# A change to a kernel

A Trainium2 kernel in Tile. Each change is traced through the code before it is run; then its result is given, and at the end why.

## The inputs

From the reference program:

~~~python
kernel_name = 'mk_gnn_resnorm_d1_gnn_r8_bc10ac'
def setup_inputs(seed: int=0):
    np.random.seed(seed)
    _w = jnp.asarray
    def _rec_inputs():
        import jax
        import jax.numpy as jnp
        _gk = jax.random.key(seed)
        x = -0.0008691 + 1 * jax.random.normal(jax.random.fold_in(_gk, 1), (6250, 128), jnp.float32)
        src = jax.random.randint(jax.random.fold_in(_gk, 2), (100000,), 0, 6250, jnp.int32)
        dst = jax.random.randint(jax.random.fold_in(_gk, 3), (100000,), 0, 6250, jnp.int32)
        _o = jnp.argsort(dst, stable=True)
        src = src[_o]
        dst = dst[_o]
        edge_type_2 = jax.random.randint(jax.random.fold_in(_gk, 12), (100000,), 0, 2, jnp.int32)
        return (x, src, dst, edge_type_2)
    x, src, dst, edge_type_2 = _rec_inputs()
    def _L0_gnn_setup():
        import jax, jax.numpy as jnp
        import numpy as np
        IN_DIM = 128
        OUT_DIM = 128
        N_NODES = 1250
        N_EDGES = 80000
        key = jax.random.key(seed)
        ks = jax.random.split(key, 9)
        X = jax.random.normal(ks[0], (N_NODES, IN_DIM), dtype=jnp.float32)
        edge_index = jax.random.randint(ks[1], (2, N_EDGES), 0, N_NODES, dtype=jnp.int64)
        edge_types = jax.random.randint(ks[2], (N_EDGES,), 0, 2, dtype=jnp.int64)
        s = 1.0 / np.sqrt(IN_DIM)
        W_data = jax.random.uniform(ks[3], (OUT_DIM, IN_DIM), minval=-s, maxval=s, dtype=jnp.float32)
        b_data = jax.random.uniform(ks[4], (OUT_DIM,), minval=-s, maxval=s, dtype=jnp.float32)
        W_control = jax.random.uniform(ks[5], (OUT_DIM, IN_DIM), minval=-s, maxval=s, dtype=jnp.float32)
        b_control = jax.random.uniform(ks[6], (OUT_DIM,), minval=-s, maxval=s, dtype=jnp.float32)
        W_self = jax.random.uniform(ks[7], (OUT_DIM, IN_DIM), minval=-s, maxval=s, dtype=jnp.float32)
        b_self = jax.random.uniform(ks[8], (OUT_DIM,), minval=-s, maxval=s, dtype=jnp.float32)
        return {'X': X, 'edge_index': edge_index, 'edge_types': edge_types, 'W_data': W_data, 'b_data': b_data, 'W_control': W_control, 'b_control': b_control, 'W_self': W_self, 'b_self': b_self}
    _L0_gnn_all = _L0_gnn_setup()
    _L0_gnn_in = {k: v for k, v in _L0_gnn_all.items() if k in ('W_data', 'b_data', 'W_control', 'b_control', 'W_self', 'b_self')}
    del _L0_gnn_all
    return {'x': x, 'src': src, 'dst': dst, 'edge_type_2': edge_type_2, 'L0_gnn_W_data': _L0_gnn_in['W_data'], 'L0_gnn_b_data': _L0_gnn_in['b_data'], 'L0_gnn_W_control': _L0_gnn_in['W_control'], 'L0_gnn_b_control': _L0_gnn_in['b_control'], 'L0_gnn_W_self': _L0_gnn_in['W_self'], 'L0_gnn_b_self': _L0_gnn_in['b_self']}
~~~

## The kernel

This version passes the check below. Parts that the changes do not touch are left out, as marked.

~~~python
from contextlib import ExitStack
from math import prod
import concourse.bass as bass
import concourse.tile as tile
from concourse import mybir
from concourse.bass import ds
from concourse.masks import make_identity
from concourse._compat import with_exitstack
F32 = mybir.dt.float32
BF16 = mybir.dt.bfloat16
I32 = mybir.dt.int32
AF = mybir.ActivationFunctionType
ALU = mybir.AluOpType
AX = mybir.AxisListType
SP = mybir.EngineType.SP
ACT = mybir.EngineType.Activation
PSUM = bass.MemoryType.PSUM
DRAM = bass.MemoryType.DRAM
P = 128
D = 128
D3 = 3 * D
N = 6250
E = 100000
NB = 49
NP = NB * P
EPS = 1e-05
BAD = 1e6
WN = 160
KT = 21
WIN = KT * P
GROUPS = [1, 2] + [4] * 8
NW = sum(GROUPS)
R = 32
W4 = WN - P
NT = 2 * NB
NS = 25
LIST = 64
EL = 6
BASE = 128.0
NGB = -(-(N - NW * WN) // P)
GT = [-(-(min(P, N - NW * WN - P * i) * 17) // P) + 1 for i in range(NGB)]
NBD = -(-(NW + NGB) // 16) * 16
RH = 4
RL = E // (125 * RH)
class Buf:
    def __init__(self, plan, pool, shape, dtype, name, bufs=1, room=None):
        self.pool, self.shape, self.dtype, self.name, self.bufs, self.room = (
            pool, shape, dtype, name, bufs, room)
        plan.rings.setdefault(name, []).append(self)
        self.users, self.keys, self.tile = [], {}, None
    @property
    def t(self):
        if self.tile is None:
            if self.room is None:
                self.tile = self.pool.tile(self.shape, self.dtype, name=self.name, bufs=self.bufs)
            else:
                p, *dims = self.shape
                t = self.pool.tile([p, self.room], self.dtype, name=self.name, bufs=self.bufs)
                names = "abcd"[: len(dims)]
                sizes = dict(zip(names, dims))
                self.tile = t[:, : prod(dims)].rearrange(
                    f"p ({' '.join(names)}) -> p {' '.join(names)}", **sizes)
        return self.tile
class Op:
    __slots__ = ("alts", "due", "lat", "deps", "after", "left", "ready", "start", "end", "out",
                 "index", "engine")
    def __init__(self, alts, due, lat):
        self.alts, self.due, self.lat = alts, due, lat
        self.deps, self.after, self.out = [], [], []
class Plan:
    SEM = 0.12
    OTHER = 0.5
    def __init__(self):
        self.ops, self.rings = [], {}
    def add(self, engine, dur, fn, due, r=(), w=(), lat=0.0):
        alts = engine if isinstance(engine, list) else [(engine, dur, fn)]
        op = Op(alts, due, lat)
        op.index = len(self.ops)
        self.ops.append(op)
        deps = set()
        for items, writes in ((r, False), (w, True)):
            for item in items:
                b, key = item if isinstance(item, tuple) else (item, None)
                for k, (ws, rs) in b.keys.items():
                    if key is None or k is None or k == key:
                        deps.update(ws)
                        if writes:
                            deps.update(rs)
                if writes and key is None:
                    b.keys = {}
                ws, rs = b.keys.setdefault(key, ([], []))
                if writes:
                    b.keys[key] = ([op], [])
                else:
                    rs.append(op)
                if not b.users or b.users[-1] is not op:
                    b.users.append(op)
        deps.discard(op)
        op.deps = list(deps)
        return op
    def since(self, op, engine):
        return op.ready + (0.0 if op.alts[0][0] == engine else self.OTHER)
    def run(self):
# ... lines 104 to 123 left out
        def offer(op):
            for e, _, _ in op.alts:
                lists.setdefault(e, []).append(op)
                free.setdefault(e, 0.0)
# ... lines 128 to 132 left out
        while len(order) < n:
# ... lines 134 to 144 left out
            if best is None:
                raise ValueError(self.stuck())
            t0, _, e, op = best
            dur, fn = next((d, f) for a, d, f in op.alts if a == e)
            op.start, op.end, op.engine = t0, t0 + dur, e
            free[e] = op.end
            for a, _, _ in op.alts:
                lists[a].remove(op)
            order.append((t0, len(order), op, fn))
            for o in op.out:
                if op in o.deps:
                    same = op.lat == 0 and all(a == e for a, _, _ in o.alts)
                    o.ready = max(o.ready, op.end + (0.0 if same else op.lat + self.SEM))
                    o.left -= 1
                if op in o.after:
                    o.ready = max(o.ready, op.start)
                    o.left -= 1
                if not o.left:
# ... lines 163 to 169 left out
        done = lambda o: o.left == -1 or hasattr(o, "start")
# ... lines 171 to 181 left out
def split(n, parts):
    return [n // parts + (i < n % parts) for i in range(parts)]
@with_exitstack
def kernel_body(ctx, tc, x, xt, edges, w, bias, out):
    nc = tc.nc
    const = ctx.enter_context(tc.tile_pool(name="const", bufs=1))
    total = const.tile([1, 1], I32, name="total")
    with ExitStack() as main:
        sums_over_windows(main, tc, x, xt, edges, w, bias, out, total)
    matched = nc.values_load(total[0:1, 0:1])
    with tc.If(matched != E), ExitStack() as rest:
        sums_over_all(rest, tc, x, xt, edges, w, bias, out)
def dve(cols, rate=1.04):
    return 0.07 + cols * rate / 1000
def act(cols):
    return 0.055 + cols / 1200
def sums_over_windows(ctx, tc, x, xt, edges, w, bias, out, total):
    nc = tc.nc
    V, A, G, T, S = nc.vector, nc.scalar, nc.gpsimd, nc.tensor, nc.sync
    dram = ctx.enter_context(tc.tile_pool(name="dram", bufs=1, space=DRAM))
    const = ctx.enter_context(tc.tile_pool(name="consts", bufs=1))
    work = ctx.enter_context(tc.tile_pool(name="work", bufs=2))
    ps = ctx.enter_context(tc.tile_pool(name="ps", bufs=1, space=PSUM))
    ctx.enter_context(tc.manual_schedule())
    plan = Plan()
    add = plan.add
    table = dram.tile([NT * P, D3], BF16, name="table")
    packed = dram.tile([len(GROUPS), 2, P, NT], BF16, name="packed")
    def B(pool, shape, dtype, name, bufs=1, room=None):
        return Buf(plan, pool, shape, dtype, name, bufs, room)
    def C(shape, dtype, name):
        return Buf(plan, const, shape, dtype, name, 1)
    T0 = 36.0
    TW = 13.0
    LAT = 0.15
    r0 = C([125, RH, 1], I32, "r0")
    add("SP", 0.1, lambda: S.dma_start(
        r0.t, edges.rearrange("(p h k) c -> p h (k c)", p=125, h=RH)[:, :, 1:2]), -10.0, w=[r0],
        lat=4.0)
    w_sb = C([D, D3], F32, "w_sb")
    b1 = C([1, D3], F32, "b1")
    add("ACT", 0.1, lambda: A.dma_start(w_sb.t, w), 0.0, [], [w_sb], lat=2.5)
    add("ACT", 0.1, lambda: A.dma_start(b1.t, bias), 0.0, [], [b1], lat=2.5)
    iota_f = C([P, P], F32, "iota_f")
    add("POOL", 0.4, lambda: G.iota(iota_f.t, pattern=[[1, P]], base=0, channel_multiplier=0,
                                    allow_small_or_imprecise_dtypes=True), 0.0, w=[iota_f])
    pid = C([P, 1], F32, "pid")
    add("POOL", 0.2, lambda: G.iota(pid.t, pattern=[[0, 1]], base=0, channel_multiplier=1,
                                    allow_small_or_imprecise_dtypes=True), 0.0, w=[pid])
    def vec(due, cols, fn, r, w, rate=1.04):
        return add("DVE", dve(cols, rate), fn, due, r, w)
    bound_f = C([P, NBD], F32, "bound_f")
# ... lines 234 to 253 left out
    iota1_b = C([P, WN], BF16, "iota1_b")
# ... lines 255 to 279 left out
    vec(1.5, P, lambda: V.tensor_scalar_mul(minus.t, ident.t, -1.0), [ident], [minus])
    wbase = C([P, NW], I32, "wbase")
    add("POOL", 0.2, lambda: G.iota(wbase.t, pattern=[[WN, NW]], base=-1, channel_multiplier=0),
        0.3, w=[wbase])
    one3 = C([P, P], BF16, "one3")
    vec(0.3, P, lambda: V.memset(one3.t, 0.0), [], [one3], 0.3)
    for i in range(3):
        vec(0.3, P, lambda i=i: V.memset(one3.t[R * i : R * i + 1, :], 1.0), [], [one3], 0.3)
    counts = C([P, len(GROUPS) + NGB], F32, "counts")
    low = lambda: B(ps, [P, 512], F32, "vt", 1)
    begun = C([125, RH, NBD], F32, "begun")
    r0f = C([125, RH], F32, "r0f")
    vec(0.3, 1, lambda: V.tensor_copy(r0f.t, r0.t[:, :, 0]), [r0], [r0f])
    sh0 = [125, RH, NBD]
    vec(0.3, RH * NBD, lambda: V.tensor_tensor(
        begun.t, bound_f.t[:125, None, :].to_broadcast(sh0), r0f.t[:, :, None].to_broadcast(sh0),
        op=ALU.is_gt), [r0f, bound_f], [begun])
    row_ps = low()
    def count_rows():
        for h in range(RH):
            T.matmul(row_ps.t[:NBD, 0:1], begun.t[:, h, :], ones.t[:125], start=h == 0,
                     stop=h == RH - 1)
# ... lines 302 to 311 left out
        in_offset=bass.IndirectOffsetOnAxis(ap=row_i.t[:, 0:1], axis=0)),
# ... lines 313 to 329 left out
    for a, b, top in tops:
        vec(0.9, b - a, lambda a=a, b=b, top=top: V.tensor_scalar_min(
            first.t[:, a:b], first_ps.t[:1, a:b], float(top)), [first_ps], [(first, a)])
    def load_edges(b, n, out_, due, buf, key, engine):
        def fn():
            eng, typ = (S, SP) if engine == "SP" else (A, ACT)
            if b:
                at = nc.values_load(
                    first.t[0:1, b : b + 1], engines=(typ,), min_val=0, max_val=E - n,
                    skip_runtime_bounds_check_because="it counts edges and is held to E - n")
                src = edges[ds(at, n), :]
            else:
                src = edges[:n, :]
            eng.dma_start(out_(), src.rearrange("(p k) c -> p k c", k=n // P))
        add(engine, 1.0 if b else 0.1, fn, due, [first] if b else [], [(buf, key)], lat=2.0)
    left = C([1, D3], F32, "left")
    mid = C([1, D3], BF16, "mid")
    brows = C([P, D3], BF16, "brows")
    vec(0.2, D3, lambda: V.memset(brows.t, 0.0), [], [brows], 0.3)
    add("ACT", 0.4, lambda: A.copy(brows.t[:1], b1.t), 0.5, [b1], [brows])
    vec(0.5, D3, lambda: V.tensor_sub(left.t, b1.t, brows.t[:1]), [b1, brows], [left])
    add("ACT", 0.4, lambda: A.copy(mid.t, left.t), 0.5, [left], [mid])
    vec(0.5, D3, lambda: V.tensor_sub(brows.t[2 * R : 2 * R + 1], left.t, mid.t), [left, mid],
        [(brows, 2)])
    add("ACT", 0.4, lambda: A.copy(brows.t[R : R + 1], mid.t), 0.6, [mid], [(brows, 1)])
    evict = lambda o, src, cols, due, r, w, lat=0.0: add(
        [("ACT", act(cols), lambda: A.copy(o(), src())),
         ("DVE", dve(cols), lambda: V.tensor_copy(o(), src()))], None, None, due, r, w, lat)
    copy = lambda o, src, cols, due, r, w: add(
        [("ACT", 0.1 + cols / 1000, lambda: A.copy(o(), src())),
         ("DVE", 0.11 + cols * 0.00104, lambda: V.tensor_copy(o(), src()))], None, None, due, r, w)
    m3 = C([P, NT, D3], BF16, "m3")
    tv = table.rearrange("(b p) c -> p b c", p=P)
    table_b = Buf(plan, None, None, None, "table_b")
    packed_b = Buf(plan, None, None, None, "packed_b")
    CH = 4
    XC = 4 * WN
    MS = 1.3
    DQ = 10
    chunks = {}
    m3_key = lambda g: [(m3, (min(g, NS - 1), i)) for i in range(3)]
    for q in range(NS):
        bs = range(2 * q, min(2 * q + 2, NB))
        nb = len(bs)
        c = 2 * q // CH
        due = 4.0 + MS * q
        if c not in chunks:
            n = min(CH, NB - c * CH) * P
            chunks[c] = xa = B(work, [D, n], F32, "xc", 3, XC)
            e = ("ACT", A) if c % 2 else ("SP", S)
            add(e[0], 0.1, lambda xa=xa, c=c, n=n, e=e: e[1].dma_start(
                xa.t, xt[:, c * CH * P : c * CH * P + n]), due - 4, [], [xa], lat=3.0)
        xa = chunks[c]
        mp = B(ps, [P, 512], F32, "g", 3)
        for i, b in enumerate(bs):
            def product(i=i, b=b, c=c, xa=xa, mp=mp, q=q):
                o = mp.t[:, 256 * i : 256 * i + 256]
                at = (b - c * CH) * P
                T.matmul(o, xa.t[:, at : at + P], w_sb.t[:, : 2 * D], start=i == 0, stop=False,
                         skip_group_check=True)
                T.matmul(o, one3.t, brows.t[:, : 2 * D], start=False, stop=q < DQ,
                         skip_group_check=True)
            add("PE", 0.58, product, due, [xa, w_sb, one3, brows], [mp])
        ts = slice(4 * q, 4 * q + 2 * nb)
        n = 2 * nb * D
        pv3 = lambda mp=mp, nb=nb: mp.t[:, : 2 * nb * D].rearrange("p (t f) -> p t f", f=D)
        mv3 = lambda i, ts=ts: m3.t[:, ts, i * D : (i + 1) * D]
        if q < DQ:
# ... lines 398 to 400 left out
            add("DVE", dve(n), lambda pv3=pv3, mv3=mv3, r1=r1: V.tensor_sub(r1.t, pv3(), mv3(0)),
                due + 1.2, [mp, (m3, (q, 0))], [r1])
            add("ACT", act(n), lambda mv3=mv3, r1=r1: A.copy(mv3(1), r1.t), due + 1.8, [r1],
                [(m3, (q, 1))])
            add("DVE", dve(n), lambda mv3=mv3, r1=r1: V.tensor_sub(mv3(2), r1.t, mv3(1)),
                due + 2.4, [r1, (m3, (q, 1))], [(m3, (q, 2))])
        for i in range(3 if q >= DQ else 0):
            d = due + 0.6 + 1.2 * i
            evict(lambda mv3=mv3, i=i: mv3(i), pv3, n, d, [mp], [(m3, (q, i))])
            if i < 2:
                def less_(mp=mp, ts=ts, i=i, nb=nb):
                    for h in range(nb):
                        T.matmul(mp.t[:, 256 * h : 256 * h + 256], minus.t,
                                 m3.t[:, ts.start + 2 * h : ts.start + 2 * h + 2,
                                      i * D : (i + 1) * D],
                                 start=False, stop=i == 1, skip_group_check=True)
                add("PE", 0.11 * nb, less_, d + 0.6, [minus, (m3, (q, i))], [mp])
        e = ("ACT", A) if q % 2 else ("SP", S)
        add(e[0], 0.1, lambda ts=ts, e=e: e[1].dma_start(tv[:, ts, :], m3.t[:, ts, :]), due + 8,
            m3_key(q), [(table_b, q)], lat=3.5)
    def own(o, lhs, n):
        qs = [(j, min(R, n - R * j)) for j in range(-(-n // R))]
        for j, m in qs:
            T.matmul(o(j, m), lhs(j, m), w_sb.t[:, 2 * D :], start=False, stop=False,
                     skip_group_check=True)
        for j, m in qs:
            T.matmul(o(j, m), one3.t[:, :m], brows.t[:, 2 * D :], start=False, stop=False,
                     skip_group_check=True)
    def close(tag, n0, step, rows, sums_a, block, due):
        nw = len(sums_a)
        nb = nw + bool(block)
        m0 = rows
        xr = B(work, [P, nb, D], F32, "xr" + tag, 2, (5 if tag == "" else 1) * D)
        h = xr
        pick = lambda ap: ap[n0 : n0 + nw * step, :].rearrange("(b p) f -> p b f", p=step)[:m0]
        late = m3_key(6)
        add("SP", 0.1, lambda: S.dma_start(xr.t[:m0, :nw, :], pick(x)), due - 20, late,
            [(xr, ("x", k)) for k in range(nw)], lat=2.5)
        mb = R * len(block)
        if block:
            xb = B(work, [D, len(block), W4], F32, "xb", 2, 4 * W4)
            for j, (at, _) in enumerate(block):
                add("SP", 0.1, lambda at=at, j=j: S.dma_start(
                    xr.t[R * j : R * j + R, nw, :], x[at : at + R, :]), due - 20, late,
                    [(xr, ("x", nw + j))], lat=2.5)
                add("SP", 0.1, lambda at=at, j=j: S.dma_start(
                    xb.t[:, j, :], xt[:, at : at + R]), due - 20, late, [(xb, j)], lat=2.5)
            f = low()
            def mms():
                o = lambda j, m: f.t[R * j : R * j + R, :D]
                for j, (_, bs) in enumerate(block):
                    T.matmul(o(j, R), fold.t, bs.t, start=True, stop=False, skip_group_check=True)
                own(o, lambda j, m: xb.t[:, j, :], mb)
            add("PE", 0.6, mms, due, [xb, w_sb, one3, brows, fold] + [b for _, b in block], [f])
        mv = B(work, [P, nb, 2], F32, "mv" + tag, 2, 10)
        for k in range(nb):
            if k < nw:
                a, da = sums_a[k]
                m = m0
                s = B(work, [P, D], F32, "s", 3)
                add("ACT", act(D), lambda a=a, s=s, m=m: A.copy(s.t[:m], a.t[:m, 0:D]), da, [a],
                    [s])
                for c in (1, 2):
                    vec(da, D, lambda a=a, s=s, c=c, m=m: V.tensor_add(
                        s.t[:m], s.t[:m], a.t[:m, c * D : (c + 1) * D]), [a, s], [s])
                keys = [("x", k)]
                got, src = s, lambda s=s, m=m: s.t[:m]
            else:
                da, m = due + 1, mb
                keys = [("x", nw + j) for j in range(len(block))]
                got, src = f, lambda f=f, m=m: f.t[:m, :D]
            vec(da, D, lambda src=src, k=k, m=m: V.scalar_tensor_tensor(
                h.t[:m, k, :], src(), 0.0, xr.t[:m, k, :], op0=ALU.max, op1=ALU.add),
                [got] + [(xr, key) for key in keys], [(h, ("a", k))] + [(h, key) for key in keys])
            st = B(work, [P, 6], F32, "st", 4)
            add("DVE", 0.2, lambda k=k, st=st, m=m: V.bn_stats(st.t[:m], h.t[:m, k, :]), da + 1,
                [(h, ("a", k))], [st])
            add("DVE", 0.1, lambda k=k, st=st, m=m: V.bn_aggr(mv.t[:m, k, :], st.t[:m]), da + 1,
                [st], [(mv, k)])
        v, s0, rr, q, rstd, nm = (B(work, [P, nb], F32, k + tag, 2, 5)
                                  for k in ("v", "s0", "rr", "q", "rstd", "nm"))
        due2 = due + 2
        parts = [(slice(0, nb), m0)] if not block or mb == m0 else [
            (slice(0, nw), m0), (slice(nw, nb), mb)]
        for c, m in parts:
            small = lambda fn, r, w, e="DVE", d=.07: add(e, d, fn, due2, r, w)
            key = c.start
            small(lambda c=c, m=m: V.tensor_scalar_add(v.t[:m, c], mv.t[:m, c, 1], EPS), [mv],
# ... lines 489 to 515 left out
        for j, (at, _) in enumerate(block):
# ... lines 517 to 519 left out
    def ranks(gi, w0, nw, when, step, engines):
# ... lines 521 to 529 left out
        fl = lambda b: b.t.rearrange("p k w d -> p (k w) d")
        f2 = lambda b: b.t.rearrange("p k w -> p (k w)")[:, :, None].to_broadcast([P, n, 2])
        F = lambda name, dt=F32: B(work, [P, KT, nw], dt, name, 1, rm)
        F2 = lambda name: B(work, [P, KT, nw, 2], BF16, name, 1, 2 * rm)
        rel, lows, inside, far, u, pay = (F(k) for k in ("rel", "low", "inside", "far", "u", "pay"))
        cb, lo = F("cb", I32), F("lo", I32)
# ... lines 536 to 570 left out
        for ci in range(4):
            hot, k0, k1 = hots[ci], ks[ci], ks[ci + 1]
            for k in range(k0, k1):
                due = when + 2 + step * k
                vec(due - (2.0 if k else 0.5), nw * NT, lambda k=k, hot=hot, k0=k0: V.tensor_tensor(
# ... lines 576 to 579 left out
                    [st1, iota1_b], [(hot, k)], 0.52)
                def mm(wt, k, start, stop, hot=hot, k0=k0):
                    m = hot.t[:, k - k0].rearrange("p w c -> p (w c)")
                    for j in range(4):
                        T.matmul(acc.t[R * j : R * j + R, : nw * NT], wt.t[:, R * j : R * j + R],
                                 m, start=start, stop=stop, skip_group_check=True)
# ... lines 586 to 607 left out
            for i, f in enumerate((lo1, to1)):
# ... lines 609 to 611 left out
                vec(dc, m * R, lambda tf=tf: tf(V), [hr, f], [(two, i)], 0.52)
            def scatter(k0=k0, k1=k1, two=two, hot=hot):
                for k in range(k0, k1):
                    for i in range(nw):
                        q = 64 * (i % 2)
                        T.matmul(vv()[q : q + 64, i // 2, :],
                                 two.t[:, (k - k0) * nw + i].rearrange("p f r -> p (f r)"),
                                 hot.t[:, k - k0, i, :], start=k == 0 and i < 2, stop=k == KT - 1,
                                 skip_group_check=True)
# ... lines 621 to 625 left out
        def take():
            if both:
                A.copy(vs.t[:, :both], vv()[:, :both])
            if both < nh:
                A.copy(vs.t[:64, both], vv()[:64, both])
        add("ACT", act(nh * NT), take, d2 + 1, [vt], [vs])
        def put():
            if both:
                S.dma_start(packed[gi, :both].rearrange("h p c -> p h c"), vs.t[:, :both])
            if both < nh:
                S.dma_start(packed[gi, both, :64], vs.t[:64, both])
        add("SP", 0.1, put, d2 + 1, [vs], [(packed_b, gi)], lat=2.0)
        to_d = B(work, [P, nw, NS, 2], BF16, "to_d", 2, 4 * NS * 2)
        for t in range(4):
            nx = NS if t < 2 else NS - 1
            for par in range(min(2, nw)):
                pn = (nw + 1 - par) // 2
                copy(lambda t=t, par=par, nx=nx: to_d.t[R * t : R * t + R, par : nw : 2, :nx, :],
                     lambda t=t, par=par, nx=nx, pn=pn:
                     vs.t[par * 64 + R : par * 64 + 2 * R, :pn, t : NT : 4][:, :, :, None]
                     .to_broadcast([R, pn, nx, 2]), pn * nx * 2, d2 + 2, [vs],
                     [(to_d, ("m", t, par))])
        pv = B(work, [P, nw, KT], F32, "pv", 1, rm)
        d3 = d2 + 3
        vec(d3, n, lambda: V.scalar_tensor_tensor(
            pv.t, slot.t.rearrange("p k w -> p w k"), BASE + R - 0.5,
            pay.t.rearrange("p k w -> p w k"), op0=ALU.is_ge, op1=ALU.mult), [slot, pay], [pv])
        m8 = B(work, [P, nw, 8], F32, "m8", 1, 32)
        for i in range(nw):
            vec(d3, KT, lambda i=i: V.max(m8.t[:, i, :], pv.t[:, i, :]), [pv], [(m8, i)])
        fl8 = B(work, [P, nw, 8], F32, "fl8", 1, 32)
        n8 = B(work, [P, nw], F32, "n8", 1, 4)
# ... lines 658 to 663 left out
        def prefix():
            for j in range(4):
                T.matmul(sp_ps.t[R * j : R * j + R, 0:nw], ltri.t[:, R * j : R * j + R], n8b.t,
                         start=True, stop=True, skip_group_check=True)
# ... lines 668 to 671 left out
        s4 = [P, nw, EL, 2]
# ... lines 673 to 691 left out
        def listed():
            for i in range(nw):
                q = 64 * (i % 2)
                o = 8 + 4 * (i // 2)
                for e in range(EL):
                    T.matmul(sp_ps.t[q : q + 64, o : o + 3], hl.t[:, i * EL + e, :],
                             f4.t[:, i, e, :], start=e == 0, stop=e == EL - 1,
                             skip_group_check=True)
        add("PE", 0.03 * nw * EL, listed, d3, [hl, f4], [sp_ps])
        ls = B(work, [P, nh, 3], F32, "ls", 1, 6)
        at = B(work, [P, nh], I32, "at", 1, 2)
# ... lines 703 to 709 left out
        for par in range(min(2, nw)):
# ... lines 711 to 748 left out
        return to_d, gls
    def sums(gi, w0, nw, placed):
        to_d, gls = placed
        xc = B(work, [D, nw * WN], F32, "xc", 3, XC)
# ... lines 753 to 755 left out
        for i in range(nw):
# ... lines 757 to 766 left out
                add("DVE", dve(half * NT, 0.26), lambda sp=sp, rs=rs: V.tensor_scalar(
                    sp.t[:, rs], sp.t[:, rs], pid1.t, None, op0=ALU.is_equal), due - 4 + q,
                    [sp, pid1], [sp])
# ... lines 770 to 779 left out
            for g in range(NS):
# ... lines 781 to 783 left out
                def stage1(g=g, gp=gp, sp=sp, last=last):
                    for t in range(2 if last else 4):
                        T.matmul(gp.t[R * t : R * t + R, :D3], sp.t[:, :, 4 * g + t],
                                 m3.t[:, 4 * g + t, :], start=True, stop=True)
# ... lines 788 to 796 left out
                def stage2(g=g, gs=gs, a=a, hot2=hot2, last=last):
                    for j in range(4):
                        T.matmul(a.t[R * j : R * j + R, :D3], hot2.t[:, g, R * j : R * j + R],
                                 gs.t, start=g == 0, stop=False, skip_group_check=True)
                    for c in range(3):
                        T.matmul(a.t[R * c : R * c + R, D3:], hot2.t[:, g, P:],
                                 gs.t[:, c * D : (c + 1) * D], start=False, stop=last,
                                 skip_group_check=True)
                add("PE", 0.22, stage2, d + 0.9, [gs, (hot2, g // 5)], [a])
                if g == 12:
                    def own_a(i=i, a=a, xc=xc):
                        own(lambda j, m: a.t[R * j : R * j + R, :D],
                            lambda j, m: xc.t[:, i * WN + R * j : i * WN + R * j + R], P)
                    add("PE", 0.3, own_a, d + 1, [xc, w_sb, one3, brows], [a])
            bs = B(work, [3 * R, D], F32, "bs", 5)
            evict(lambda bs=bs: bs.t, lambda a=a: a.t[: 3 * R, D3:], D, due + TW + 0.8, [a], [bs])
            got.append((w0 + i, a, due + TW + 0.8, bs))
        return got
    def gathered(bi, when, step):
        nt, n0 = GT[bi], NW * WN + bi * P
        nn = min(P, N - n0)
        gi = len(GROUPS) + bi
        top = max(GT)
        G2 = lambda name, dt=F32: B(work, [P, nt], dt, "t_" + name, 2, top)
        raw = B(work, [P, nt, 3], I32, "t_raw", 2, 3 * top)
        load_edges(NW + bi, nt * P, lambda: raw.t, when - 12, raw, None, "SP")
        rel, lows, ins, far, code = (G2(k) for k in ("rel", "lows", "ins", "far", "code"))
        cb, idx = G2("cb", I32), G2("idx", I32)
        d = when - 6
        vec(d, nt, lambda: V.tensor_scalar_add(rel.t, raw.t[:, :, 1], 1.0 - n0), [raw], [rel])
        vec(d, nt, lambda: V.tensor_single_scalar(lows.t, rel.t, nn + 0.5, op=ALU.is_lt), [rel],
            [lows])
        vec(d, nt, lambda: V.scalar_tensor_tensor(
            ins.t, rel.t, 0.5, lows.t, op0=ALU.is_ge, op1=ALU.mult,
            accum_out=counts.t[:, gi : gi + 1]), [rel, lows], [ins, (counts, gi)])
        vec(d, nt, lambda: V.tensor_single_scalar(cb.t, raw.t[:, :, 0], 7,
                                                  op=ALU.arith_shift_right), [raw], [cb])
        vec(d, nt, lambda: V.tensor_single_scalar(far.t, raw.t[:, :, 2], 0.0, op=ALU.not_equal),
            [raw], [far])
        vec(d, nt, lambda: V.tensor_add(far.t, far.t, cb.t), [far, cb], [far])
        vec(d, nt, lambda: V.scalar_tensor_tensor(
            idx.t, far.t, 128.0, raw.t[:, :, 0], op0=ALU.mult, op1=ALU.add), [far, raw], [idx])
        vec(d, nt, lambda: V.tensor_mul(code.t, rel.t, ins.t), [rel, ins], [code])
        xc = B(work, [D, P], F32, "t_xc", 2)
        add("SP", 0.1, lambda: S.dma_start(xc.t[:, :nn], xt[:, n0 : n0 + nn]), when, m3_key(6), [xc],
            lat=2.5)
        ga = B(ps, [P, 512], F32, "ga", 1)
        for k in range(nt):
            at = when + step * k
            m = B(work, [P, D3], BF16, "t_msg", 8)
            add("POOL", 1.25, lambda m=m, k=k: G.indirect_dma_start(
                out=m.t, out_offset=None, in_=table[:, :],
                in_offset=bass.IndirectOffsetOnAxis(ap=idx.t[:, k : k + 1], axis=0)),
                at, [idx, table_b], [m], lat=2.0)
            hot = B(work, [P, P], BF16, "t_hot", 4)
            vec(at + 2, P, lambda hot=hot, k=k: V.tensor_scalar(
                hot.t, iota1_b.t[:, :P], code.t[:, k : k + 1], None, op0=ALU.is_equal),
                [code, (iota1_b, 0)], [hot], 0.26)
            def mm(m=m, hot=hot, k=k):
                for j in range(-(-nn // R)):
                    T.matmul(ga.t[R * j : R * j + R, :D3], hot.t[:, R * j : R * j + R], m.t,
                             start=k == 0, stop=False, skip_group_check=True)
            add("PE", 0.165, mm, at + 4.5, [hot, m], [ga])
        end = when + step * nt + 6
        add("PE", 0.3, lambda: own(lambda j, m: ga.t[R * j : R * j + m, :D],
                                   lambda j, m: xc.t[:, R * j : R * j + m], nn), end,
            [xc, w_sb, one3, brows], [ga])
        close("g", n0, nn, nn, [(ga, end)], [], end + 2)
    w0 = 0
    todo = []
    for gi, nw in enumerate(GROUPS):
        if gi == 0:
            when, step, engines = 3.0, 0.9, ["SP"]
        elif gi == 1:
            when, step, engines = 18.0, 1.1, ["SP", "ACT"]
        else:
            when, step, engines = T0 + w0 * TW - 58, 1.8, ["SP"]
            if gi == 2:
                when, step = 36.0, 1.3
        todo.append((gi, w0, nw, when, step, engines))
        w0 += nw
    placed = [ranks(*a) for a in todo]
    held = []
    for gi, w0, nw, *_ in todo:
        got = sums(gi, w0, nw, placed[gi])
        held += [(i * WN + P, bs) for i, _, _, bs in got]
        block, held = (held, []) if gi else ([], held)
        close("", w0 * WN, WN, P, [(a, d) for _, a, d, _ in got], block,
              T0 + (w0 + nw) * TW + 2)
    total_tiles = sum(GT)
    g0, g1 = T0 + 2 * TW, T0 + (NW - 2) * TW
    done = 0
    for bi, nt in enumerate(GT):
        gathered(bi, g0 + (g1 - g0) * done / total_tiles, (g1 - g0) / max(total_tiles, 20))
        done += nt
    total_ps = low()
    nt = len(GROUPS) + NGB
    add("PE", 0.1, lambda: T.matmul(total_ps.t[:1, :nt], ones.t, counts.t, start=True, stop=True),
        1e4, [ones, counts], [total_ps])
    total_f = C([1, 1], F32, "total_f")
    vec(1e4, nt, lambda: V.tensor_reduce(total_f.t, total_ps.t[:1, :nt], axis=AX.X, op=ALU.add),
        [total_ps], [total_f])
    vec(1e4, 1, lambda: V.tensor_copy(total, total_f.t), [total_f], [])
    plan.run()
def sums_over_all(ctx, tc, x, xt, edges, w, bias, out):
    nc = tc.nc
    dram = ctx.enter_context(tc.tile_pool(name="dram_all", bufs=1, space=DRAM))
    const = ctx.enter_context(tc.tile_pool(name="const_all", bufs=1))
    work = ctx.enter_context(tc.tile_pool(name="work_all", bufs=2))
    ps = ctx.enter_context(tc.tile_pool(name="ps_all", bufs=1, space=PSUM))
    EC = 125
    rows = dram.tile([2 * NP, D], F32, name="rows_all")
    own = dram.tile([NP, D], F32, name="own_all")
    sums = dram.tile([N + P, D], F32, name="sums")
    w_sb = const.tile([D, D3], F32, name="w_all")
    nc.sync.dma_start(w_sb, w)
    b_sb = const.tile([1, D3], F32, name="b_all")
    nc.sync.dma_start(b_sb, bias)
    one = const.tile([1, P], F32, name="one_all")
    nc.vector.memset(one, 1.0)
    for b in range(NB):
        xs = work.tile([D, P], F32, name="xs_all")
        nc.sync.dma_start(xs, xt[:, b * P : (b + 1) * P])
        y = ps.tile([P, D3], F32, name="y_all")
        nc.tensor.matmul(y, xs, w_sb, start=True, stop=False)
        nc.tensor.matmul(y, one, b_sb, start=False, stop=True)
        ys = work.tile([P, D3], F32, name="ys_all")
# ... lines 924 to 928 left out
    ident = const.tile([P, P], F32, name="ident_all")
    make_identity(nc, ident)
    earlier = const.tile([P, P], F32, name="earlier")
    nc.vector.memset(earlier, 1.0)
    nc.gpsimd.affine_select(earlier, earlier, pattern=[[-1, P]], compare_op=ALU.is_gt,
                            fill=0.0, base=0, channel_multiplier=1)
    spare = const.tile([P, 1], F32, name="spare")
    nc.gpsimd.iota(spare, pattern=[[0, 1]], base=N, channel_multiplier=1,
                   allow_small_or_imprecise_dtypes=True)
    zero = const.tile([P, D], F32, name="zero")
    nc.vector.memset(zero, 0.0)
    for n0 in range(0, N + P, P):
        n = min(P, N + P - n0)
        nc.sync.dma_start(sums[n0 : n0 + n, :], zero[:n])
    with tc.For_i(0, E, EC) as i:
        e = work.tile([EC, 3], I32, name="e")
        nc.sync.dma_start(e, edges[ds(i, EC), :])
        far = work.tile([EC, 1], I32, name="far_all")
        nc.vector.tensor_scalar(far, e[:, 2:3], 0.0, float(NP), op0=ALU.not_equal, op1=ALU.mult)
        idx1 = work.tile([EC, 1], I32, name="idx1")
        nc.vector.tensor_add(idx1, far, e[:, 0:1])
        m = work.tile([EC, D], F32, name="m")
# ... lines 951 to 954 left out
        to = work.tile([EC, 1], F32, name="to")
        nc.vector.tensor_copy(to, e[:, 1:2])
        to_ps = ps.tile([EC, EC], F32, name="to_ps")
        nc.tensor.transpose(to_ps, to.to_broadcast([EC, EC]), ident[:EC, :EC])
        same = work.tile([EC, EC], F32, name="same")
        nc.vector.tensor_single_scalar(same, to_ps, to, op=ALU.is_equal)
        again = work.tile([EC, EC], F32, name="again")
        n_again = work.tile([EC, 1], F32, name="n_again")
        nc.vector.scalar_tensor_tensor(again, same, 1.0, earlier[:EC, :EC], op0=ALU.mult,
                                       op1=ALU.mult, accum_out=n_again)
        away = work.tile([EC, 1], F32, name="away")
        nc.vector.tensor_sub(away, spare[:EC], to)
        nc.vector.scalar_tensor_tensor(away, n_again, 0.0, away, op0=ALU.is_gt, op1=ALU.mult)
        dest = work.tile([EC, 1], I32, name="dest")
        nc.vector.tensor_add(dest, away, to)
        sum_ps = ps.tile([EC, D], F32, name="sum_ps")
        nc.tensor.matmul(sum_ps, same, m, start=True, stop=True)
        sm = work.tile([EC, D], F32, name="sm")
# ... lines 973 to 977 left out
    for b in range(NB):
# ... lines 979 to 981 left out
        for name, src in (("s_in", sums), ("o_in", own), ("x_in", x)):
            t = work.tile([P, D], F32, name=name)
            nc.sync.dma_start(t[:n], src[bs, :])
            parts.append(t)
        h = work.tile([P, D], F32, name="h_all")
        nc.vector.tensor_add(h[:n], parts[0][:n], parts[1][:n])
        nc.vector.scalar_tensor_tensor(h[:n], h[:n], 0.0, parts[2][:n], op0=ALU.max, op1=ALU.add)
        st = work.tile([P, 6], F32, name="st_all")
        nc.vector.bn_stats(st[:n], h[:n])
        mv = work.tile([P, 2], F32, name="mv_all")
        nc.vector.bn_aggr(mv[:n], st[:n])
        v = work.tile([P, 4], F32, name="v_all")
# ... lines 994 to 1003 left out
def kernel(x, src, dst, edge_type_2, L0_gnn_W_data, L0_gnn_b_data, L0_gnn_W_control,
# ... lines 1005 to 1021 left out
    args = [
        nc.dram_tensor(name, a.shape, mybir.dt.from_np(a.dtype), kind="ExternalInput").ap()
        for name, a in arrays.items()
    ]
    args.append(nc.dram_tensor("out_0", (N, D), F32, kind="ExternalOutput").ap())
# ... lines 1027 to 1031 left out
~~~

## The check

Each version is built for the chip and then run in the instruction-level simulator with its race detector on. The run must end, and the outputs must be finite and agree with the reference within bounds. A version can fail by a data race, a semaphore race, a deadlock, NaN or inf, wrong values, a read of memory that it has not written, or a refusal by the build. The simulator fills memory that was never written with NaN and refuses most reads of bytes that still belong to an earlier tile. Tile gives a tile its slot at its first write; tiles of one tag take their slots in the order in which the code first writes them, while other ready work may be reordered; a deadlock over slots is found when the kernel is built.

## Change 1, to the kernel above

~~~diff
--- before.py
+++ after.py
@@ -28,7 +28,7 @@
 WN = 160
 KT = 21
 WIN = KT * P
-GROUPS = [1, 2] + [4] * 8
+GROUPS = [1, 2] + [4] * 7
 NW = sum(GROUPS)
 R = 32
 W4 = WN - P
@@ -39,6 +39,7 @@
 BASE = 128.0
 NGB = -(-(N - NW * WN) // P)
 GT = [-(-(min(P, N - NW * WN - P * i) * 17) // P) + 1 for i in range(NGB)]
+GB = 4
 NBD = -(-(NW + NGB) // 16) * 16
 RH = 4
 RL = E // (125 * RH)
@@ -68,7 +69,7 @@
         self.alts, self.due, self.lat = alts, due, lat
         self.deps, self.after, self.out = [], [], []
 class Plan:
-    SEM = 0.12
+    HOP = {"PE": 0.22, "ACT": 0.15, "DVE": 0.11, "POOL": 0.12, "SP": 0.12}
     OTHER = 0.5
     def __init__(self):
         self.ops, self.rings = [], {}
@@ -154,7 +155,7 @@
             for o in op.out:
                 if op in o.deps:
                     same = op.lat == 0 and all(a == e for a, _, _ in o.alts)
-                    o.ready = max(o.ready, op.end + (0.0 if same else op.lat + self.SEM))
+                    o.ready = max(o.ready, op.end + (0.0 if same else op.lat + self.HOP[e]))
                     o.left -= 1
                 if op in o.after:
                     o.ready = max(o.ready, op.start)
@@ -213,7 +214,7 @@
         return Buf(plan, const, shape, dtype, name, 1)
     T0 = 36.0
     TW = 13.0
-    LAT = 0.15
+    LAT = 0.1
     r0 = C([125, RH, 1], I32, "r0")
     add("SP", 0.1, lambda: S.dma_start(
         r0.t, edges.rearrange("(p h k) c -> p h (k c)", p=125, h=RH)[:, :, 1:2]), -10.0, w=[r0],
@@ -358,6 +359,8 @@
     copy = lambda o, src, cols, due, r, w: add(
         [("ACT", 0.1 + cols / 1000, lambda: A.copy(o(), src())),
          ("DVE", 0.11 + cols * 0.00104, lambda: V.tensor_copy(o(), src()))], None, None, due, r, w)
+    acopy = lambda o, src, cols, due, r, w: add(
+        "ACT", 0.1 + cols / 1000, lambda: A.copy(o(), src()), due, r, w)
     m3 = C([P, NT, D3], BF16, "m3")
     tv = table.rearrange("(b p) c -> p b c", p=P)
     table_b = Buf(plan, None, None, None, "table_b")
@@ -376,11 +379,11 @@
         if c not in chunks:
             n = min(CH, NB - c * CH) * P
             chunks[c] = xa = B(work, [D, n], F32, "xc", 3, XC)
-            e = ("ACT", A) if c % 2 else ("SP", S)
+            e = ("ACT", A) if c == 1 else ("SP", S)
             add(e[0], 0.1, lambda xa=xa, c=c, n=n, e=e: e[1].dma_start(
-                xa.t, xt[:, c * CH * P : c * CH * P + n]), due - 4, [], [xa], lat=3.0)
+                xa.t, xt[:, c * CH * P : c * CH * P + n]), due - 5, [], [xa], lat=3.0)
         xa = chunks[c]
-        mp = B(ps, [P, 512], F32, "g", 3)
+        mp = B(ps, [P, 512], F32, *(("a", 2) if q % 5 > 2 else ("g", 3)))
         for i, b in enumerate(bs):
             def product(i=i, b=b, c=c, xa=xa, mp=mp, q=q):
                 o = mp.t[:, 256 * i : 256 * i + 256]
@@ -415,9 +418,11 @@
                                       i * D : (i + 1) * D],
                                  start=False, stop=i == 1, skip_group_check=True)
                 add("PE", 0.11 * nb, less_, d + 0.6, [minus, (m3, (q, i))], [mp])
-        e = ("ACT", A) if q % 2 else ("SP", S)
-        add(e[0], 0.1, lambda ts=ts, e=e: e[1].dma_start(tv[:, ts, :], m3.t[:, ts, :]), due + 8,
-            m3_key(q), [(table_b, q)], lat=3.5)
+        if q % 2 or q == NS - 1:
+            t0 = 4 * (q - q % 2)
+            add("SP", 0.1, lambda t0=t0, t1=ts.stop: S.dma_start(
+                tv[:, t0:t1, :], m3.t[:, t0:t1, :]), due + 8, m3_key(q) + m3_key(q - q % 2),
+                [(table_b, q)], lat=4.5)
     def own(o, lhs, n):
         qs = [(j, min(R, n - R * j)) for j in range(-(-n // R))]
         for j, m in qs:
@@ -439,12 +444,14 @@
         mb = R * len(block)
         if block:
             xb = B(work, [D, len(block), W4], F32, "xb", 2, 4 * W4)
+            b0, b1_ = block[0][0] - P, block[-1][0] + R
             for j, (at, _) in enumerate(block):
                 add("SP", 0.1, lambda at=at, j=j: S.dma_start(
                     xr.t[R * j : R * j + R, nw, :], x[at : at + R, :]), due - 20, late,
                     [(xr, ("x", nw + j))], lat=2.5)
-                add("SP", 0.1, lambda at=at, j=j: S.dma_start(
-                    xb.t[:, j, :], xt[:, at : at + R]), due - 20, late, [(xb, j)], lat=2.5)
+            add("SP", 0.1, lambda: S.dma_start(
+                xb.t, xt[:, b0:b1_].rearrange("d (b p) -> d b p", p=WN)[:, :, P:]), due - 20, late,
+                [xb], lat=2.5)
             f = low()
             def mms():
                 o = lambda j, m: f.t[R * j : R * j + R, :D]
@@ -458,22 +465,20 @@
                 a, da = sums_a[k]
                 m = m0
                 s = B(work, [P, D], F32, "s", 3)
-                add("ACT", act(D), lambda a=a, s=s, m=m: A.copy(s.t[:m], a.t[:m, 0:D]), da, [a],
-                    [s])
-                for c in (1, 2):
-                    vec(da, D, lambda a=a, s=s, c=c, m=m: V.tensor_add(
-                        s.t[:m], s.t[:m], a.t[:m, c * D : (c + 1) * D]), [a, s], [s])
+                vec(da, D3 + 70, lambda a=a, s=s, m=m: V.tensor_reduce(
+                    s.t[:m], a.t[:m, :D3].rearrange("p (c d) -> p d c", c=3), axis=AX.X,
+                    op=ALU.add), [a], [s])
                 keys = [("x", k)]
                 got, src = s, lambda s=s, m=m: s.t[:m]
             else:
                 da, m = due + 1, mb
                 keys = [("x", nw + j) for j in range(len(block))]
                 got, src = f, lambda f=f, m=m: f.t[:m, :D]
-            vec(da, D, lambda src=src, k=k, m=m: V.scalar_tensor_tensor(
+            vec(da, D + 70, lambda src=src, k=k, m=m: V.scalar_tensor_tensor(
                 h.t[:m, k, :], src(), 0.0, xr.t[:m, k, :], op0=ALU.max, op1=ALU.add),
                 [got] + [(xr, key) for key in keys], [(h, ("a", k))] + [(h, key) for key in keys])
             st = B(work, [P, 6], F32, "st", 4)
-            add("DVE", 0.2, lambda k=k, st=st, m=m: V.bn_stats(st.t[:m], h.t[:m, k, :]), da + 1,
+            add("DVE", 0.28, lambda k=k, st=st, m=m: V.bn_stats(st.t[:m], h.t[:m, k, :]), da + 1,
                 [(h, ("a", k))], [st])
             add("DVE", 0.1, lambda k=k, st=st, m=m: V.bn_aggr(mv.t[:m, k, :], st.t[:m]), da + 1,
                 [st], [(mv, k)])
@@ -640,7 +645,7 @@
             nx = NS if t < 2 else NS - 1
             for par in range(min(2, nw)):
                 pn = (nw + 1 - par) // 2
-                copy(lambda t=t, par=par, nx=nx: to_d.t[R * t : R * t + R, par : nw : 2, :nx, :],
+                acopy(lambda t=t, par=par, nx=nx: to_d.t[R * t : R * t + R, par : nw : 2, :nx, :],
                      lambda t=t, par=par, nx=nx, pn=pn:
                      vs.t[par * 64 + R : par * 64 + 2 * R, :pn, t : NT : 4][:, :, :, None]
                      .to_broadcast([R, pn, nx, 2]), pn * nx * 2, d2 + 2, [vs],
@@ -812,56 +817,78 @@
             evict(lambda bs=bs: bs.t, lambda a=a: a.t[: 3 * R, D3:], D, due + TW + 0.8, [a], [bs])
             got.append((w0 + i, a, due + TW + 0.8, bs))
         return got
-    def gathered(bi, when, step):
-        nt, n0 = GT[bi], NW * WN + bi * P
-        nn = min(P, N - n0)
-        gi = len(GROUPS) + bi
-        top = max(GT)
-        G2 = lambda name, dt=F32: B(work, [P, nt], dt, "t_" + name, 2, top)
-        raw = B(work, [P, nt, 3], I32, "t_raw", 2, 3 * top)
-        load_edges(NW + bi, nt * P, lambda: raw.t, when - 12, raw, None, "SP")
-        rel, lows, ins, far, code = (G2(k) for k in ("rel", "lows", "ins", "far", "code"))
-        cb, idx = G2("cb", I32), G2("idx", I32)
-        d = when - 6
-        vec(d, nt, lambda: V.tensor_scalar_add(rel.t, raw.t[:, :, 1], 1.0 - n0), [raw], [rel])
-        vec(d, nt, lambda: V.tensor_single_scalar(lows.t, rel.t, nn + 0.5, op=ALU.is_lt), [rel],
+    gbase = C([P, NGB], I32, "gbase")
+    add("POOL", 0.2, lambda: G.iota(gbase.t, pattern=[[P, NGB]], base=NW * WN - 1,
+                                    channel_multiplier=0), 3, w=[gbase])
+    def gathered(bis, when, step):
+        nt, k_ = GT[bis[0]], len(bis)
+        n = nt * k_
+        gi = len(GROUPS) + bis[0]
+        top = GB * max(GT)
+        raw = B(work, [P, k_, nt, 3], I32, "t_raw", 2, 3 * top)
+        for j, bi in enumerate(bis):
+            load_edges(NW + bi, nt * P, lambda j=j: raw.t[:, j], when - 14 + 0.1 * j, raw, j, "SP")
+        G2 = lambda name, dt=F32: B(work, [P, k_, nt], dt, "t_" + name, 1, top)
+        rel, lows, ins, far = (G2(k) for k in ("rel", "lows", "ins", "far"))
+        cb, idx = G2("cb", I32), B(work, [P, n], I32, "t_idx", 2, top)
+        code = B(work, [P, n, 2], BF16, "t_code", 2, 2 * top)
+        d = when - 8
+        nn = min(P, N - NW * WN - P * bis[0])
+        fl = lambda b: b.t.rearrange("p b k -> p (b k)")
+        f2 = lambda b: fl(b)[:, :, None].to_broadcast([P, n, 2])
+        vec(d, n, lambda: V.tensor_sub(
+            rel.t, raw.t[:, :, :, 1], gbase.t[:, bis[0] : bis[0] + k_, None].to_broadcast(
+                [P, k_, nt])), [raw, gbase], [rel])
+        vec(d, n, lambda: V.tensor_single_scalar(lows.t, rel.t, nn + 0.5, op=ALU.is_lt), [rel],
             [lows])
-        vec(d, nt, lambda: V.scalar_tensor_tensor(
+        vec(d, n, lambda: V.scalar_tensor_tensor(
             ins.t, rel.t, 0.5, lows.t, op0=ALU.is_ge, op1=ALU.mult,
             accum_out=counts.t[:, gi : gi + 1]), [rel, lows], [ins, (counts, gi)])
-        vec(d, nt, lambda: V.tensor_single_scalar(cb.t, raw.t[:, :, 0], 7,
-                                                  op=ALU.arith_shift_right), [raw], [cb])
-        vec(d, nt, lambda: V.tensor_single_scalar(far.t, raw.t[:, :, 2], 0.0, op=ALU.not_equal),
-            [raw], [far])
-        vec(d, nt, lambda: V.tensor_add(far.t, far.t, cb.t), [far, cb], [far])
-        vec(d, nt, lambda: V.scalar_tensor_tensor(
-            idx.t, far.t, 128.0, raw.t[:, :, 0], op0=ALU.mult, op1=ALU.add), [far, raw], [idx])
-        vec(d, nt, lambda: V.tensor_mul(code.t, rel.t, ins.t), [rel, ins], [code])
-        xc = B(work, [D, P], F32, "t_xc", 2)
-        add("SP", 0.1, lambda: S.dma_start(xc.t[:, :nn], xt[:, n0 : n0 + nn]), when, m3_key(6), [xc],
-            lat=2.5)
-        ga = B(ps, [P, 512], F32, "ga", 1)
-        for k in range(nt):
-            at = when + step * k
-            m = B(work, [P, D3], BF16, "t_msg", 8)
-            add("POOL", 1.25, lambda m=m, k=k: G.indirect_dma_start(
-                out=m.t, out_offset=None, in_=table[:, :],
-                in_offset=bass.IndirectOffsetOnAxis(ap=idx.t[:, k : k + 1], axis=0)),
-                at, [idx, table_b], [m], lat=2.0)
-            hot = B(work, [P, P], BF16, "t_hot", 4)
-            vec(at + 2, P, lambda hot=hot, k=k: V.tensor_scalar(
-                hot.t, iota1_b.t[:, :P], code.t[:, k : k + 1], None, op0=ALU.is_equal),
-                [code, (iota1_b, 0)], [hot], 0.26)
-            def mm(m=m, hot=hot, k=k):
-                for j in range(-(-nn // R)):
-                    T.matmul(ga.t[R * j : R * j + R, :D3], hot.t[:, R * j : R * j + R], m.t,
-                             start=k == 0, stop=False, skip_group_check=True)
-            add("PE", 0.165, mm, at + 4.5, [hot, m], [ga])
-        end = when + step * nt + 6
-        add("PE", 0.3, lambda: own(lambda j, m: ga.t[R * j : R * j + m, :D],
-                                   lambda j, m: xc.t[:, R * j : R * j + m], nn), end,
-            [xc, w_sb, one3, brows], [ga])
-        close("g", n0, nn, nn, [(ga, end)], [], end + 2)
+        vec(d, n, lambda: V.tensor_single_scalar(cb.t, raw.t[:, :, :, 0], 7,
+                                                 op=ALU.arith_shift_right), [raw], [cb])
+        vec(d, n, lambda: V.tensor_single_scalar(far.t, raw.t[:, :, :, 2], 0.0,
+                                                 op=ALU.not_equal), [raw], [far])
+        vec(d, n, lambda: V.tensor_add(far.t, far.t, cb.t), [far, cb], [far])
+        vec(d, n, lambda: V.scalar_tensor_tensor(
+            idx.t.rearrange("p (b k) -> p b k", k=nt), far.t, 128.0, raw.t[:, :, :, 0],
+            op0=ALU.mult, op1=ALU.add), [far, raw], [idx])
+        vec(d, 2 * n, lambda: V.tensor_tensor(code.t, f2(rel), f2(ins), op=ALU.mult), [rel, ins],
+            [code])
+        KB = 6
+        for j, bi in enumerate(bis):
+            n0 = NW * WN + bi * P
+            xc = B(work, [D, P], F32, "t_xc", 2)
+            start = when + step * nt * j
+            add("SP", 0.1, lambda xc=xc, n0=n0: S.dma_start(xc.t[:, :nn], xt[:, n0 : n0 + nn]),
+                start, m3_key(6), [xc], lat=2.5)
+            ga = B(ps, [P, 512], F32, "ga", 1)
+            for k in range(nt):
+                at = start + step * k
+                kk = j * nt + k
+                if k % KB == 0:
+                    kn = min(KB, nt - k)
+                    hot = B(work, [P, kn, P], BF16, "t_hot", 2, KB * P)
+                    s4 = [P, kn, P // 2, 2]
+                    vec(at + 1, kn * P, lambda hot=hot, kk=kk, kn=kn, s4=s4: V.tensor_tensor(
+                        hot.t.rearrange("p k (c d) -> p k c d", d=2),
+                        iota1_b.t[:, :P].rearrange("p (c d) -> p c d", d=2)[:, None]
+                        .to_broadcast(s4), code.t[:, kk : kk + kn, None, :].to_broadcast(s4),
+                        op=ALU.is_equal), [code, (iota1_b, 0)], [hot], 0.52)
+                m = B(work, [P, D3], BF16, "t_msg", 6)
+                add("POOL", 1.25, lambda m=m, kk=kk: G.indirect_dma_start(
+                    out=m.t, out_offset=None, in_=table[:, :],
+                    in_offset=bass.IndirectOffsetOnAxis(ap=idx.t[:, kk : kk + 1], axis=0)),
+                    at, [idx, table_b], [m], lat=2.0)
+                def mm(m=m, hot=hot, k=k, ga=ga):
+                    for i in range(-(-nn // R)):
+                        T.matmul(ga.t[R * i : R * i + R, :D3], hot.t[:, k % KB, R * i : R * i + R],
+                                 m.t, start=k == 0, stop=False, skip_group_check=True)
+                add("PE", 0.165, mm, at + 4.5, [hot, m], [ga])
+            end = start + step * nt + 6
+            add("PE", 0.3, lambda ga=ga, xc=xc: own(
+                lambda i, m: ga.t[R * i : R * i + m, :D],
+                lambda i, m: xc.t[:, R * i : R * i + m], nn), end, [xc, w_sb, one3, brows], [ga])
+            close("g", n0, nn, nn, [(ga, end)], [], end + 2)
     w0 = 0
     todo = []
     for gi, nw in enumerate(GROUPS):
@@ -883,12 +910,15 @@
         block, held = (held, []) if gi else ([], held)
         close("", w0 * WN, WN, P, [(a, d) for _, a, d, _ in got], block,
               T0 + (w0 + nw) * TW + 2)
-    total_tiles = sum(GT)
     g0, g1 = T0 + 2 * TW, T0 + (NW - 2) * TW
+    step = max((g1 - g0) / max(sum(GT), 20), 1.3)
     done = 0
-    for bi, nt in enumerate(GT):
-        gathered(bi, g0 + (g1 - g0) * done / total_tiles, (g1 - g0) / max(total_tiles, 20))
-        done += nt
+    full = len(GT) - (GT[-1] != GT[0])
+    for b0 in range(0, NGB, GB):
+        for bis in (range(b0, min(b0 + GB, full)), range(max(b0, full), min(b0 + GB, NGB))):
+            if len(bis):
+                gathered(list(bis), g0 + step * done, step)
+                done += sum(GT[bi] for bi in bis)
     total_ps = low()
     nt = len(GROUPS) + NGB
     add("PE", 0.1, lambda: T.matmul(total_ps.t[:1, :nt], ones.t, counts.t, start=True, stop=True),
~~~

### Trace

1. The diff, hunk by hunk.
   - `GROUPS` loses one 4; `GB = 4` is added; NW, NGB, GT, `packed` and `counts` are resized.
   - `SEM` becomes `HOP`, indexed by engine; `LAT` becomes 0.1.
   - `acopy` is added, ACT only, and used for `to_d`.
   - Projection: issuing queues of the `xc` loads change; `mp` uses PSUM tag "a" (2) when `q % 5 > 2`, else "g" (3).
   - Table stores are paired, two `q` per DMA.
   - `close`: one `xb` DMA; `s` comes from one `tensor_reduce`; duration estimates change.
   - `gathered` takes a list of blocks: `gbase`, merged `t_raw`, `t_idx`, `t_code`, batched `t_hot`, and `counts` column `gi`.
   - The driver loop forms the lists.

2. Constants. NW = 1 + 2 + 28 = 31 and 31·160 = 4960, so 1290 nodes remain. NGB = ceil(1290/128) = 11. GT is 18 for blocks 0 to 9 (2176/128 = 17, plus 1). The last block has 10 nodes: ceil(170/128) + 1 = 3. NBD is 48 for 42 entries, as it was for 41 before. `counts` has 9 + 11 = 20 columns.

3. `HOP[e]`: `e` comes from `alts`, and the printed names are PE, ACT, DVE, POOL and SP, all of them keys. Part of `run` is left out, so another use of `SEM` there cannot be seen. The costs steer ordering and, for ops with two `alts`, the engine; Tile still has dependencies to enforce.

4. PSUM tag "a". Could a projection bank meet a window accumulator? Trip q=0 takes "g", q=3 and q=4 take "a", q=24 takes "a" (24 % 5 = 4). The tile is `[P, 512]` F32, 2048 bytes, one bank. For two blocks, the first `start=i == 0` matmul clears the bits of the whole bank; the second block's columns 256..511 then overwrite, as the Trainium skill's PSUM page describes for disjoint columns. The tile has its own slot until its readers release it, which closes this at the tile level. The "a" allocation inside `sums` is left out.

5. Paired table stores. q=0 issues nothing. q=1 stores `tv[:, 0:8]`; q=13 stores 48:56; q=24 has `t0 = 96` and `ts.stop = 98`. All 98 columns are covered. The reads list `m3_key(q) + m3_key(q - q % 2)`, so both halves are ordered before the DMA. A gather reads `table_b` with key None, and `add` then collects every keyed writer. Complete.

6. `xb`. For group 1, `held` holds windows 0, 1, 2: b0 = 0, b1_ = 2·160 + 128 + 32 = 480, and `[:, :, P:]` yields `[128, 3, 32]`, equal to `xb.t`. For the last group, windows 27..30: b0 = 4320, b1_ = 4960, giving four blocks. The windows are consecutive, so 160 always divides the span. The step `[xb]` is written whole before `mms` reads it.

7. `tensor_reduce` in `close`: the view `p (c d) -> p d c` gives `[m, 128, 3]` from PSUM, reduced over X to `[m, 128]`. There is one PSUM input and an SBUF output in F32, which VectorE may do. The accumulator's columns 0..383 are written by `stage2` or `mm`. The sum over c of the three strips equals the former copy plus two adds.

8. Lists from the driver. `full = 11 - 1 = 10`. b0=0 gives [0,1,2,3] and an empty second range. b0=4 gives [4,5,6,7]. b0=8 gives [8,9] and then [10]. All 11 blocks are visited. Within a list `nt` is equal, so `GT[bis[0]]` holds; `nn` is 128 for lists 1 to 3 and 10 for [10].

9. Codes. `gbase` is 4959 + 128·b, written by an iota for all 11 columns, so `rel = dst - n0 + 1` lies in 1..nn inside the block. Those integers up to 128 are exact in bf16, and outside entries become 0 through `ins`. `f2` gives `[P, n, 2]`, matching `code`. For k=0, `code.t[:, kk:kk+6, None, :]` broadcasts to `[P, 6, 64, 2]`; for 18 tiles the batches start at 0, 6, 12; block 10 uses kn=3. `hot.t[:, k % KB, ...]` then picks the right tile, and the lambda's `hot` default is the current batch.

10. Ring depth. `t_hot` has 2 slots and `t_msg` 6: a batch's hot is read by six matmuls, each needing only its own message, so messages free in order. `t_raw`, `t_idx` and `t_code` have 2. The single-slot scratch is finished by `code` and `idx` of the same list. No cycle appears in the printed lines; `stuck` is left out.

11. Space in the gather path: `t_hot` grows from 1024 to 3072 bytes per partition, `t_msg` falls by 1536, and the small tiles grow by a few KiB at most. The whole total cannot be formed.

12. `counts`. Which columns are written? Formerly `gi = len(GROUPS) + bi` ran for every block. Now `gi = len(GROUPS) + bis[0]`, with one `accum_out=counts.t[:, gi : gi + 1]` per list. The lists start at 0, 4, 8, 10, so columns 9, 13, 17 and 19 are written here. Columns 10, 11, 12, 14, 15, 16 and 18 get no writer in `gathered`. The `ranks` writes are in left-out lines; they belong to the nine groups.

13. Is there an initial fill? `counts = C([P, len(GROUPS) + NGB], F32, "counts")` is followed directly by `low = ...`, with no memset, and the diff adds none. `C` only makes a `Buf`. Lines 302 to 311 and 313 to 329 are left out, so a fill there cannot be excluded, but none is shown.

14. Who reads them? `T.matmul(total_ps.t[:1, :nt], ones.t, counts.t, ...)` with `nt = len(GROUPS) + NGB` = 20 streams all 20 columns. The dependency on `[ones, counts]` waits only for writers that exist. Seven columns of a once-allocated constant tile are thus read without ever being written, on every schedule. Their NaN fill would give seven NaN sums, and `tensor_reduce` would make `total_f` NaN. The later fallback under `tc.If(matched != E)` could mask the output, but the read comes first.

15. Remaining: `acopy` keeps operands and shapes and only fixes the engine; ScalarE may copy SBUF to SBUF. The queue changes of the `xc` loads leave the same bytes and the same declared write.

16. Weighing. The only fault found is certain from the printed lines: the final count reads columns 10, 11, 12, 14, 15, 16 and 18 of `counts`, whose writers went away when the per-block accumulations were merged. The forecast is a read of never-written memory at the total matmul, whose nearest other label is the NaN it yields. The doubt is a possible fill in a left-out line.

Verdict before the run: it reads memory that it has not written, or goes out of bounds (chance of passing: 17 in 100).

### Result

The version read memory that it had not written, or went out of bounds.

~~~text
RuntimeError: Attempt to read data for sbuf tensor counts_131 (id: 34) accessed memory that's partially uninitialized
~~~

## Trying a fix

Steps 12 to 14 found it. The message's `counts_131` is the `counts` tile (131 and id 34 are build numbers), partially uninitialized in columns 10, 11, 12, 14, 15, 16 and 18. They need zeros; one early fill keeps the merged accumulation and the final sum of 20 columns.

~~~diff
--- before.py
+++ after.py
@@ -288,4 +288,5 @@
         vec(0.3, P, lambda i=i: V.memset(one3.t[R * i : R * i + 1, :], 1.0), [], [one3], 0.3)
     counts = C([P, len(GROUPS) + NGB], F32, "counts")
+    vec(0.3, len(GROUPS) + NGB, lambda: V.memset(counts.t, 0.0), [], [counts])
     low = lambda: B(ps, [P, 512], F32, "vt", 1)
     begun = C([125, RH, NBD], F32, "begun")
~~~

The fill writes all 20 columns under key None, so every later keyed accumulation and the total matmul depend on it. Unused columns add zero, leaving the matched sum unchanged. It adds one small VectorE op and no space. The main doubt is a second fault that the read hid, such as wrong values in the left-out group code or in the fallback, which the build and most of the run would not have shown. Chance of passing: 86 in 100.

The patched version passed the check.

The pass confirms that the zero fill closes the read of `counts` and that no second fault lay behind it in the check; the patched version was not run on a chip. It does not prove each hunk of the change alone. The patch cures the fault and gives up nothing: the merged lists stay. Seven columns are still summed, now as zeros; sizing `counts` by lists would be another place to mend.

## Why change 1 failed

The rule is the check's own: a plain matmul's read of SBUF must find every byte written, and a wait on declared writers supplies no value where no writer exists. In the kernel before the change, `gi = len(GROUPS) + bi` ran for every block, so each block filled its own column.

On a chip (not run), leftover bytes would enter `total` and so steer `tc.If(matched != E)`. A mismatch runs the fallback; whether outputs suffer is not settled.

The trace in hindsight. Step 12 decided it, by listing the columns that lost their writer; step 14 supplied the reader of all 20. The result settles step 13's doubt: no left-out line fills all of `counts` before the read. Steps 3, 4, 10 and 12 touched left-out lines (`run`, `sums`, `stuck`, `ranks`) and said so. Step 11 had no total, so space there rested on small growth; the patched version's pass shows that it fits.

To carry over. When several blocks are merged under one accumulator column, recount the columns written against the width that any later instruction reads, and check that the columns left over are filled before that read or are left out of it.
